# A change to a kernel

A Trainium2 kernel in raw Bass. Each change is traced through the code before it is run; then its result is given, and at the end why.

## The inputs

From the reference program:

~~~python
kernel_name = 'mk_seq_postln_d1_jaxref_r8_70a0e4'
~~~

The reference program's inputs, by name, type and shape:

~~~text
L0_attn_states: float32 [8, 256, 128]
L0_attn_Wq: float32 [128, 1024]
L0_attn_bq: float32 [1024]
L0_attn_Wk: float32 [128, 1024]
L0_attn_bk: float32 [1024]
L0_attn_Wv: float32 [128, 1024]
L0_attn_bv: float32 [1024]
L0_attn_Wo: float32 [1024, 128]
L0_attn_bo: float32 [128]
L0_ffn_centroids: float32 [8, 128]
L0_ffn_ln_g: float32 [8, 128]
L0_ffn_ln_b: float32 [8, 128]
L0_ffn_w1: float32 [8, 512, 128]
L0_ffn_b1: float32 [8, 512]
L0_ffn_w2: float32 [8, 128, 512]
L0_ffn_b2: float32 [8, 128]
~~~

## The kernel

This version passes the check below. Parts that the changes do not touch are left out, as marked.

~~~python
import math
from contextlib import ExitStack
import concourse.bass as bass
from concourse import mybir
from concourse.alu_op_type import AluOpType as ALU
ACT = mybir.ActivationFunctionType
AX = mybir.AxisListType
F32 = mybir.dt.float32
F32R = mybir.dt.float32r
BF16 = mybir.dt.bfloat16
F16 = mybir.dt.float16
I32 = mybir.dt.int32
U32 = mybir.dt.uint32
P = 128
EPS = 1e-5
BLOCK_TILES = 4
BLOCK = BLOCK_TILES * P
PAD_TILES = 8
ROW = P + 4
ALPHA, TOKEN, MEAN, RSTD = P, P + 1, P + 2, P + 3
LOADS = 12
RING = 4
PROB_FACTOR = 16.0
VALUE_FACTOR = 4096.0
def work_plan(first):
    plan = []
    for i in range(8):
        if i == 0:
            plan.append(("xT", 0))
        if i == 6 and not first:
            plan.append(("x1T", 0))
        plan += [("q", i), ("k", i)]
        if i == 3 and not first:
            plan.append(("proj", 0))
        if i >= 3 or not first:
# ... lines 36 to 43 left out
TAIL_PLAN = [("ctxT", 0), ("proj", 0), ("ctxT", 1), ("ctxT", 2), ("attn", 0), ("x1T", 0), ("aff", 0),
             ("rank", 0), ("count", 0)]
WORK_BANKS = 3
def attention_moe(nc, x, Wq, bq, Wk, bk, Wv, bv, Wo, bo, cen, ln_g, ln_b, w1, b1, w2, b2, out):
    B, S, D = x.shape
    HD = Wq.shape[1]
    E, F, _ = w1.shape
    N = B * S
    DH = 64
    C = HD // P
    BLOCKS = N // BLOCK
    FK = F // P
    TILES = N // P + E - 1
    DV = DH + 1
    WBC = F + FK + 2
    SLOTS = E * N + PAD_TILES * P
    assert (S, D, DH * 2, C, BLOCK) == (2 * P, P, P, 8, 2 * S)
    slots = nc.dram_tensor("slots", [SLOTS, ROW], F32, kind="Internal").ap()
    x_rows = x.rearrange("b s d -> (b s) d")
    out_rows = out.rearrange("b s d -> (b s) d")
    with ExitStack() as ctx:
        def sb(name, shape, dt=F32):
            return ctx.enter_context(nc.sbuf_tensor(name, shape, dt))
        def sem(name):
            return ctx.enter_context(nc.semaphore(name))
        ps_scores = ctx.enter_context(nc.psum_tensor("ps_scores", [P, 3, 512], F32))
        ps_ctx = ctx.enter_context(nc.psum_tensor("ps_ctx", [P, 2, 512], F32))
        ps_work = ctx.enter_context(nc.psum_tensor("ps_work", [P, WORK_BANKS, 512], F32))
# ... lines 72 to 74 left out
        before = sb("before", [P, P], BF16)
# ... lines 76 to 83 left out
        small_rows = sb("small_rows", [P, P])
        small = sb("small", [P, P])
        bv_parts = sb("bv_parts", [64, HD], F32R)
        b2_all = sb("b2_all", [P, E, D])
        x_in = sb("x_in", [P, BLOCK_TILES, D])
        x_res = sb("x_res", [P, BLOCK_TILES, D])
        xT_hi = sb("xT_hi", [P, BLOCK], F32R)
        xT_lo = sb("xT_lo", [P, BLOCK], F32R)
        w_hi = [sb(f"w_hi{n}", [P, HD], F32R) for n in range(4)]
        w_lo = [sb(f"w_lo{n}", [P, HD], F32R) for n in range(4)]
        w2T = sb("w2T", [P, E * F])
        qT, kT, v32 = (w2T[:, n * 2 * BLOCK:(n + 1) * 2 * BLOCK].rearrange("p (a c) -> p a c", a=2) for n in range(3))
        v_hi = sb("v_hi", [P, BLOCK_TILES, 2 * C, DV], F16)
        v_lo = sb("v_lo", [P, BLOCK_TILES, 2 * C, DH], F16)
        p_hi = sb("p_hi", [P, 2, 3 * BLOCK], F16)
        p_lo = sb("p_lo", [P, 2, 3 * BLOCK], F16)
        log_factor = sb("log_factor", [P, 1])
        probs = sb("probs", [P, 2, 3 * BLOCK])
        rden = sb("rden", [P, 2, BLOCK_TILES, 1])
        ctxn = sb("ctxn", [P, 2, BLOCK_TILES, 2, DH])
        cT_hi = sb("cT_hi", [P, C, BLOCK], F32R)
        cT_lo = sb("cT_lo", [P, C, BLOCK], F32R)
        aT = sb("aT", [P, BLOCK])
        bv_row = v32[0:1].rearrange("p a c -> p (a c)")
        y = sb("y", [P, BLOCK_TILES, D])
        stats = sb("stats", [P, BLOCK_TILES, 6])
        mv = sb("mv", [P, BLOCK_TILES, 2])
        var_eps = sb("var_eps", [P, BLOCK_TILES, 1])
        minus_half = sb("minus_half", [P, BLOCK_TILES, 1])
        rstd = sb("rstd", [P, BLOCK_TILES, 1])
        pay = sb("pay", [P, BLOCK_TILES, ROW])
        x1T = sb("x1T", [P, BLOCK])
        cenT = sb("cenT", [P, E])
        aff = sb("aff", [P, BLOCK_TILES, E])
        top = sb("top", [P, BLOCK_TILES, 8])
        top_at = sb("top_at", [P, BLOCK_TILES, 8], U32)
        top_f = sb("top_f", [P, BLOCK_TILES, 1])
        exp_neg = sb("exp_neg", [P, BLOCK_TILES, 1])
        exp_one = sb("exp_one", [P, BLOCK_TILES, 1])
        chosen = sb("chosen", [P, BLOCK_TILES, E], BF16)
        seen = sb("seen", [P, E], BF16)
        block_sum = sb("block_sum", [P, E, 1])
        slot8 = sb("slot8", [P, BLOCK_TILES, E])
        slot8c = sb("slot8c", [P, BLOCK_TILES, E])
        slot_f = sb("slot_f", [P, BLOCK_TILES, 1])
        slot_i = sb("slot_i", [P, BLOCK_TILES], U32)
        token_f = sb("token_f", [P, BLOCK_TILES, 1])
        w1n = sb("w1n", [P, E * FK, D])
        w2n = sb("w2n", [P, E, F])
        wb = sb("wb", [P, E * WBC])
        stage = wb[:, 0:4 * HD]
        n_e = sb("n_e", [P, E])
        over = sb("over", [P, E, 16])
# ... lines 137 to 148 left out
        def over_weights(side, parts, width):
            at = taken[side]
            taken[side] += parts * width
            return free[side][:, at:taken[side]].rearrange("p (a d) -> p a d", a=parts)
# ... lines 153 to 168 left out
        ident_ready = sem("ident_ready")
        w_hi_ready = sem("w_hi_ready")
        x_loaded = sem("x_loaded")
        xres_loaded = sem("xres_loaded")
        wproj_loaded = [sem(f"wproj_loaded{n}") for n in range(4)]
        qk_bias_loaded = sem("qk_bias_loaded")
        bv_loaded = sem("bv_loaded")
        bv_cleared = sem("bv_cleared")
        small_loaded = sem("small_loaded")
        wffn_loaded = sem("wffn_loaded")
        small_turned = sem("small_turned")
        small_ready = sem("small_ready")
        slots_filled = sem("slots_filled")
        wproj_split = sem("wproj_split")
        pool_step = sem("pool_step")
        dve_step = sem("dve_step")
# ... lines 185 to 229 left out
        def work(s, kind, i=0):
            plan = TAIL_PLAN if isinstance(s, str) else first_plan if isinstance(s, int) and s == 0 else steady_plan
            k = plan.index((kind, i))
            bank = bank_of(plan, k)
            n = sum(bank_of(plan, j) == bank for j in range(k + 1))
            if plan is not first_plan:
                n = n + bank_uses(first_plan, bank)
            if plan is steady_plan:
                n = n + (s - 1) * bank_uses(steady_plan, bank)
            if plan is TAIL_PLAN:
                n = n + (BLOCKS - 1) * bank_uses(steady_plan, bank)
            return bank, n
        def bank_of(plan, k):
            return (k - (plan.index(("k", 7)) if plan is not TAIL_PLAN else -1)) % WORK_BANKS
        def bank_uses(plan, bank):
            return sum(bank_of(plan, j) == bank for j in range(len(plan)))
        def last_keys(s):
            for plan in (first_plan, steady_plan):
                assert [bank_of(plan, j) for j in range(plan.index(("k", 7)), len(plan))].count(0) == 1
            return 0, bank_uses(first_plan, 0) + (s - 1) * bank_uses(steady_plan, 0)
        def wait(eng, s, value):
            if isinstance(value, int) and value <= 0:
                return
            eng.wait_ge(s, value)
        def table_row(n, engine, most):
            _, values = nc.values_load_multi_w_load_instructions(
                table[0:1, n, 0:TILES], engines=(engine,), min_val=0, max_val=most,
                skip_runtime_bounds_check_because="the table's values are clamped to the experts' and slots' ranges")
            return values
        BQ, BK, BO, B1, LG, LB, CEN = 0, C, 2 * C, 2 * C + 1, 2 * C + 1 + E * FK, 2 * C + 1 + E * FK + E, 2 * C + 1 + E * FK + 2 * E
        SMALL = CEN + E
        N_SMALL = 5
        BODY_LINKS = 35
        block = ctx.enter_context(nc.Block())
        @block.sync
        def _(sp):
            def x_tiles(s):
                return x_rows[bass.ds(s * BLOCK, BLOCK), :].rearrange("(t p) d -> p t d", p=P)
            sp.dma_start(x_in[:], x_tiles(0)).then_inc(x_loaded, 16)
            for n, w in enumerate((Wq, Wk, Wv)):
                sp.dma_start(stage[:, n * HD:(n + 1) * HD], w).then_inc(wproj_loaded[n], 16)
                if n == 0:
                    sp.dma_start(bv_row, bv.rearrange("(o n) -> o n", o=1)).then_inc(bv_loaded, 16)
            sp.dma_start(stage[:, 3 * HD:4 * HD].rearrange("p (c d) -> p c d", c=C),
                         Wo.rearrange("(c p) d -> p c d", p=P)).then_inc(wproj_loaded[3], 16)
            sp.wait_ge(exp_done, 2)
            sp.dma_start(w1n[:].rearrange("p (e k) d -> p e k d", e=E),
# ... lines 277 to 287 left out
            def body(s):
                b, n = work(s - 1, "xT")
                sp.wait_ge(work_drained[b], n)
                sp.dma_start(x_in[:], x_tiles(s)).then_inc(x_loaded, 16)
                wait(sp, y_ready, s - 1)
                sp.dma_start(x_res[:], x_tiles(s - 1)).then_inc(xres_loaded, 16)
# ... lines 294 to 301 left out
            def load_weights(j):
                if j >= RING:
                    sp.wait_ge(hT_ready, FK * (j - RING + 1))
                sp.dma_start(wst[:, j % RING, :], wb[:, bass.ds(experts[j] * WBC, WBC)]).then_inc(wst_loaded[j % RING], 16)
            def load_rows(j):
                if j >= LOADS:
                    sp.wait_ge(stored[j % LOADS], 16 * (j // LOADS))
                sp.dma_start(xg[:, j % LOADS, :], slots[bass.ds(rows[j], P), :]).then_inc(slots_loaded[j % LOADS], 16)
# ... lines 310 to 320 left out
        def _(pool):
            count = [0]
            def link(ins):
                count[0] += 1
                ins.then_inc(pool_step, 1)
                pool.wait_ge(pool_step, count[0])
            pool.memset(small_rows[:], 0.0).then_inc(memset_done, 1)
            link(pool.memset(ident[:], 0.0))
            pool.affine_select(out=ident[:], in_=ident[:], compare_op=ALU.not_equal, fill=1.0, base=0,
                               pattern=[[-1, P]], channel_multiplier=1).then_inc(ident_ready, 1)
            pool.memset(bv_parts[:].bitcast(F32), 0.0).then_inc(bv_cleared, 1)
            link(pool.memset(fill[:], 0.0))
            link(pool.iota(fill[:].bitcast(I32)[:, TOKEN:TOKEN + 1], pattern=[[0, 1]], base=N, channel_multiplier=1))
# ... lines 334 to 355 left out
            def mask(g, par):
                for part, (start, end, step) in enumerate(((0, 2 * BLOCK, S), (2 * BLOCK, 3 * BLOCK, P))):
                    pool.wait_ge(exp_done, 2 * g + part + 1)
                    v = probs[:, par, start:end].rearrange("p (n q) -> p n q", q=step)[:, :, 0:P]
                    pool.tensor_tensor(v, v, seen_keys[:].unsqueeze(1).broadcast_to([P, 4, P]),
                                       ALU.mult).then_inc(probs_masked, 1)
            def root(b, inner):
                pool.wait_ge(var_ready, 2 * b + inner + 1)
                pool.tensor_tensor(pay[:, :, RSTD:RSTD + 1] if inner else rstd[:], var_eps[:], minus_half[:],
                                   ALU.pow).then_inc(rstd_ready, 1)
            def scatter(b):
                pool.wait_ge(slot_ready, b + 1)
                pool.sem_inc(scatter_begun, 1)
                for t in range(BLOCK_TILES):
                    pool.indirect_dma_start(slots, bass.IndirectOffsetOnAxis(ap=slot_i[:, t:t + 1], axis=0),
                                            pay[:, t, :], None, bounds_check=SLOTS - 1,
                                            oob_is_err=False).then_inc(scattered, 16)
            def body(s, steady=True):
                first = isinstance(s, int) and s == 0
                for i in range(8):
                    if i or not first:
                        mask(8 * s - 1 + i, (i + 1) % 2)
                    if i == 1 and steady:
                        root(s - 2, 1)
                    if i == 2 and steady:
                        scatter(s - 2)
                    if i == 4 and not first:
                        root(s - 1, 0)
            body(0, False)
# ... lines 385 to 402 left out
        def _(act):
            def tanh_qk(s, i):
                par = i % 2
                for kind, dst, base in (("q", qT, BQ), ("k", kT, BK)):
                    b, n = work(s, kind, i)
                    act.wait_ge(work_filled[b], n)
                    act.activation(dst[:, par, :], ps_work[:, b, :], ACT.Tanh,
                                   bias=small[:, base + i:base + i + 1]).then_inc(work_drained[b], 1)
            def tanh_v(s, u):
                b, n = work(s, "v", u)
                act.wait_ge(work_filled[b], n)
                wait(act, v_split, 8 * s + u - 1)
                act.activation(v32[:, u % 2, :], ps_work[:, b, :], ACT.Tanh).then_inc(work_drained[b], 1)
            def high_probs(g, par):
                for part, cols in enumerate((slice(0, 2 * BLOCK), slice(2 * BLOCK, 3 * BLOCK))):
                    act.wait_ge(probs_masked, 2 * g + part + 1)
                    act.copy(p_hi[:, par, cols], probs[:, par, cols]).then_inc(p_hi_ready, 1)
            def exp_scores(g, par):
                act.wait_ge(scores_ready, g + 1)
                ps = ps_scores[:].rearrange("p b c -> p (b c)")
                for cols in (slice(0, 2 * BLOCK), slice(2 * BLOCK, 3 * BLOCK)):
                    act.activation(probs[:, par, cols], ps[:, cols], ACT.Exp, scale=DH ** -0.5,
                                   bias=log_factor[:]).then_inc(exp_done, 1)
            def tanh_out(s):
                b, n = work(s, "proj")
                act.wait_ge(work_filled[b], n)
                act.activation(aT[:], ps_work[:, b, :], ACT.Tanh, bias=small[:, BO:BO + 1]).then_inc(work_drained[b], 1)
            def copy_x1T(s):
                b, n = work(s, "x1T")
                act.wait_ge(work_filled[b], n)
                act.copy(x1T[:], ps_work[:, b, :]).then_inc(work_drained[b], 1)
            def exp_gate(blk):
                act.wait_ge(top_ready, blk + 1)
                act.activation(exp_neg[:], top[:, :, 0:1], ACT.Exp, scale=-1.0).then_inc(expneg_ready, 1)
            def body(s, first=False):
                for i in range(8):
                    if i or not first:
                        exp_scores(8 * s - 1 + i, (i + 1) % 2)
                    if i == 6 and not first:
                        copy_x1T(s)
                    tanh_qk(s, i)
                    if i == 0 and first:
                        act.wait_ge(small_turned, 2)
                        act.copy(small[:, 2 * C:SMALL], ps_ctx[:, 1, 2 * C:SMALL]).then_inc(small_ready, 1)
                        act.wait_ge(small_ready, 2)
                    if i == 3 and not first:
                        tanh_out(s)
                    if i or not first:
                        high_probs(8 * s - 1 + i, (i + 1) % 2)
                    if i < 2:
                        tanh_v(s, 2 * i)
                        tanh_v(s, 2 * i + 1)
                    if 2 <= i <= 5:
                        tanh_v(s, i + 2)
                    if i == 7 and not first:
                        exp_gate(s - 1)
            act.wait_ge(memset_done, 1)
            act.dma_start(small_rows[BQ:BQ + C, :], bq.rearrange("(c p) -> c p", p=P)).then_inc(qk_bias_loaded, 16)
            act.dma_start(small_rows[BK:BK + C, :], bk.rearrange("(c p) -> c p", p=P)).then_inc(qk_bias_loaded, 16)
            for n in range(2):
                act.wait_ge(wproj_loaded[n], 16)
                act.copy(w_hi[n][:], stage[:, n * HD:(n + 1) * HD]).then_inc(w_hi_ready, 1)
            for row, n, src in ((BO, 1, bo.rearrange("(c p) -> c p", p=P)), (B1, E * FK, b1.rearrange("e (k p) -> (e k) p", p=P)),
                                (LG, E, ln_g), (LB, E, ln_b), (CEN, E, cen)):
                act.dma_start(small_rows[row:row + n, :], src).then_inc(small_loaded, 16)
            act.wait_ge(small_turned, 1)
            act.copy(small[:, 0:2 * C], ps_ctx[:, 0, 0:2 * C]).then_inc(small_ready, 1)
            act.wait_ge(wproj_loaded[2], 16)
            act.copy(w_hi[2][:], stage[:, 2 * HD:3 * HD]).then_inc(w_hi_ready, 1)
            act.wait_ge(small_ready, 1)
            act.wait_ge(consts_ready, 2)
            body(0, True)
            with act.Fori(1, BLOCKS) as s:
                body(s)
            exp_scores(8 * BLOCKS - 1, 1)
            high_probs(8 * BLOCKS - 1, 1)
            wbv = wb[:].rearrange("p (e c) -> p e c", e=E)
            def drain_turned(n):
                act.wait_ge(turned, n + 1)
                dst = wbv[:, n, 0:F] if n < E else w2T[:, (n - E) * F:(n - E + 1) * F]
                act.copy(dst, ps_scores[:, n % 3, :]).then_inc(turn_drained, 1)
            for n in range(5):
                drain_turned(n)
            tanh_out("tail")
            for n in range(5, 11):
                drain_turned(n)
            copy_x1T("tail")
            for n in range(11, 16):
                drain_turned(n)
            exp_gate(BLOCKS - 1)
            def relu(j):
                act.wait_ge(h_filled, j + 1)
                for k in range(FK):
                    act.activation(hT[:, j % 2, k * P:(k + 1) * P], ps_scores[:, j % 2, k * P:(k + 1) * P], ACT.Relu,
                                   bias=wst[:, j % RING, F + k:F + k + 1]).then_inc(hT_ready, 1)
            def twice(j):
                act.wait_ge(slots_loaded[j % LOADS], 16 * (j // LOADS + 1))
                act.mul(xx[:, j % RING, :], xg[:, j % LOADS, 0:D], 2.0).then_inc(twice_ready, 1)
            def deviation(j):
                act.wait_ge(mvout_ready, j + 1)
                act.activation(sd3[:, j % 2, :], mv3[:, j % 2, 1:2], ACT.Sqrt, bias=eps[:]).then_inc(sdout_ready, 1)
            for j in range(TILES + 3):
                if j < TILES:
                    relu(j)
                    twice(j)
                if 2 <= j < TILES + 2:
                    deviation(j - 2)
        @block.vector
        def _(dve):
            before_piece, in_piece = [0], [0]
            def link(ins):
                in_piece[0] += 1
                ins.then_inc(dve_step, 1)
                dve.wait_ge(dve_step, before_piece[0] + in_piece[0])
            def low_weights(n):
                dve.wait_ge(w_hi_ready, n + 1)
                dve.tensor_tensor(w_lo[n][:], stage[:, n * HD:(n + 1) * HD], w_hi[n][:],
                                  ALU.subtract).then_inc(wproj_split, 1)
            def split_xT(s):
                b, n = work(s, "xT")
                dve.wait_ge(work_filled[b], n)
                link(dve.tensor_copy(xT_hi[:], ps_work[:, b, :]))
                dve.tensor_tensor(xT_lo[:], ps_work[:, b, :], xT_hi[:], ALU.subtract).then_inc(work_drained[b], 1)
            def normalise(g, par):
                dve.wait_ge(ctx_ready, g + 1)
                c = ps_ctx[:, :, 0:BLOCK_TILES * DV].rearrange("p h (t e) -> p h t e", e=DV)
                link(dve.reciprocal(rden[:], c[:, :, :, DH:DV]))
                dve.tensor_tensor(ctxn[:, par].rearrange("p t h d -> p h t d"), c[:, :, :, 0:DH],
                                  rden[:].broadcast_to([P, 2, BLOCK_TILES, DH]), ALU.mult).then_inc(ctx_normed, 1)
            def low_probs(g, par):
                for part, cols in enumerate((slice(0, 2 * BLOCK), slice(2 * BLOCK, 3 * BLOCK))):
                    dve.wait_ge(p_hi_ready, 2 * g + part + 1)
                    dve.tensor_tensor(p_lo[:, par, cols], probs[:, par, cols], p_hi[:, par, cols],
                                      ALU.subtract).then_inc(probs_ready, 1)
            def split_v(s, u):
                b, n = work(s, "v", u)
                t, heads = u % 4, slice(u // 4 * C, (u // 4 + 1) * C)
                dve.wait_ge(work_drained[b], n)
                src, hi = v32[:, u % 2, :].rearrange("p (h d) -> p h d", d=DH), v_hi[:, t, heads, 0:DH]
                link(dve.tensor_scalar(hi, src, VALUE_FACTOR, None, ALU.mult))
                dve.scalar_tensor_tensor(out=v_lo[:, t, heads, :], in0=src, scalar=VALUE_FACTOR, in1=hi,
                                         op0=ALU.mult, op1=ALU.subtract).then_inc(v_split, 1)
            def split_cT(s, i, c):
                b, n = work(s, "ctxT", i)
                dve.wait_ge(work_filled[b], n)
                link(dve.tensor_copy(cT_hi[:, c, :], ps_work[:, b, :]))
                dve.tensor_tensor(cT_lo[:, c, :], ps_work[:, b, :], cT_hi[:, c, :], ALU.subtract).then_inc(work_drained[b], 1)
            def residual_1(s, blk):
                b, n = work(s, "attn")
# ... lines 552 to 564 left out
            def layer_norm_1(blk):
                dve.wait_ge(rstd_ready, 2 * blk + 1)
                wait(dve, scattered, 16 * BLOCK_TILES * blk)
                for t in range(BLOCK_TILES):
                    last = dve.tensor_scalar(pay[:, t, 0:D], y[:, t, :], mv[:, t, 0:1], rstd[:, t, :],
                                             ALU.subtract, ALU.mult)
                last.then_inc(x1_ready, 1)
            def inner_stats(blk):
                dve.wait_ge(x1_ready, blk + 1)
                for t in range(BLOCK_TILES):
                    last = dve.bn_stats(stats[:, t, :], pay[:, t, 0:D])
                link(last)
                dve.sem_inc(wait_taken, 1)
                for t in range(BLOCK_TILES):
                    last = dve.bn_aggr(mv[:, t, :], stats[:, t, :])
                link(last)
                dve.tensor_copy(pay[:, :, MEAN:MEAN + 1], mv[:, :, 0:1])
                dve.tensor_scalar(var_eps[:], mv[:, :, 1:2], EPS, None, ALU.add).then_inc(var_ready, 1)
# ... lines 583 to 600 left out
            def take_ranks(s):
                b, n = work(s, "rank")
                dve.wait_ge(work_filled[b], n)
                dve.tensor_tensor(slot8[:], ps_work[:, b, 0:BLOCK_TILES * E].rearrange("p (t e) -> p t e", e=E),
                                  region[:].unsqueeze(1).broadcast_to([P, BLOCK_TILES, E]),
                                  ALU.add).then_inc(work_drained[b], 1)
            def place(s, blk):
                dve.wait_ge(rstd_ready, 2 * blk + 2)
                dve.wait_ge(expneg_ready, blk + 1)
                link(dve.tensor_scalar(exp_one[:], exp_neg[:], 1.0, None, ALU.add))
                dve.reciprocal(pay[:, :, ALPHA:ALPHA + 1], exp_one[:])
                dve.tensor_copy(pay[:].bitcast(I32)[:, :, TOKEN:TOKEN + 1], token_f[:])
                b, n = work(s, "rank")
                dve.wait_ge(work_drained[b], n)
                link(dve.tensor_tensor(slot8c[:], slot8[:], chosen[:], ALU.mult))
                link(dve.tensor_reduce(slot_f[:], slot8c[:], AX.X, ALU.add))
                dve.tensor_copy(slot_i[:].unsqueeze(2), slot_f[:]).then_inc(slot_ready, 1)
                dve.tensor_scalar(token_f[:], token_f[:], float(BLOCK), None, ALU.add)
                if not isinstance(s, str):
                    link(dve.tensor_reduce(block_sum[:], chosen[:].rearrange("p t e -> p e t"), AX.X, ALU.add))
                    dve.tensor_tensor(seen[:].unsqueeze(2), seen[:].unsqueeze(2), block_sum[:], ALU.add).then_inc(seen_ready, 1)
            def body(s, first=False, steady=True):
                for i in range(8):
                    if i == 0:
                        if first:
                            dve.wait_ge(bv_cleared, 1)
                            dve.wait_ge(bv_loaded, 16)
                            link(dve.tensor_copy(bv_parts[0:1, :], bv_row))
                            dve.tensor_tensor(bv_parts[32:33, :], bv_row, bv_parts[0:1, :],
                                              ALU.subtract).then_inc(wproj_split, 1)
                            low_weights(0)
                        split_xT(s)
                        if steady:
                            take_ranks(s - 1)
                    if i == 0 and first:
                        low_weights(1)
                        low_weights(2)
                    if i == 2 and first:
                        dve.wait_ge(wproj_loaded[3], 16)
                        src = stage[:, 3 * HD:4 * HD]
                        link(dve.tensor_copy(w_hi[3][:], src))
                        dve.tensor_tensor(w_lo[3][:], src, w_hi[3][:], ALU.subtract).then_inc(wproj_split, 1)
                        dve.wait_ge(small_ready, 2)
                        dve.tensor_copy(cenT[:], small[:, CEN:CEN + E])
                        dve.memset(seen[:], 0.0).then_inc(seen_ready, 1)
                    if i >= 2 or not first:
                        normalise(8 * s - 2 + i, i % 2)
                    if i >= 3 or not first:
                        split_cT(s, i, (i + 5) % 8)
                    if i == 5 and not first:
                        layer_norm_1(s - 1)
                    if i or not first:
                        low_probs(8 * s - 1 + i, (i + 1) % 2)
                    if i < 2:
                        split_v(s, 2 * i)
                        split_v(s, 2 * i + 1)
                    if 2 <= i <= 5:
                        split_v(s, i + 2)
                    if not first:
                        if i == 4:
                            residual_1(s, s - 1)
                        if i == 6:
                            choose(s, s - 1)
                    if i == 0 and steady:
                        inner_stats(s - 2)
                    if i == 1 and steady:
                        place(s - 1, s - 2)
            body(0, first=True, steady=False)
            body(1, steady=False)
            before_loop = in_piece[0]
            with dve.Fori(2, BLOCKS) as s:
                before_piece[0], in_piece[0] = before_loop + (s - 2) * BODY_LINKS, 0
                body(s)
                assert in_piece[0] == BODY_LINKS, in_piece[0]
            before_piece[0], in_piece[0] = before_loop + (BLOCKS - 2) * BODY_LINKS, 0
            take_ranks(BLOCKS - 1)
            normalise(8 * BLOCKS - 2, 0)
            split_cT("tail", 0, C - 3)
            inner_stats(BLOCKS - 2)
            low_probs(8 * BLOCKS - 1, 1)
            place(BLOCKS - 1, BLOCKS - 2)
            split_cT("tail", 1, C - 2)
            normalise(8 * BLOCKS - 1, 1)
            split_cT("tail", 2, C - 1)
            wbv = wb[:].rearrange("p (e c) -> p e c", e=E)
            dve.tensor_copy(wbv[:, :, F:F + FK], small[:, B1:B1 + E * FK].rearrange("p (e k) -> p e k", e=E))
            dve.tensor_copy(wbv[:, :, F + FK:F + FK + 1], small[:, LG:LG + E].unsqueeze(2))
            dve.tensor_copy(wbv[:, :, F + FK + 1:F + FK + 2], small[:, LB:LB + E].unsqueeze(2))
            residual_1("tail", BLOCKS - 1)
            layer_norm_1(BLOCKS - 1)
            inner_stats(BLOCKS - 1)
            choose("tail", BLOCKS - 1)
            take_ranks("tail")
            place("tail", BLOCKS - 1)
            b, n = work("tail", "count")
            dve.wait_ge(work_filled[b], n)
            link(dve.tensor_copy(n_e[:], ps_work[:, b, 0:E]))
            link(dve.tensor_tensor(over[:], n_e[:].unsqueeze(2).broadcast_to([P, E, 16]),
                                   thresholds[:].unsqueeze(1).broadcast_to([P, E, 16]), ALU.is_gt))
            link(dve.tensor_reduce(tiles_e[:].unsqueeze(2), over[:], AX.X, ALU.add))
            link(dve.tensor_tensor(ends8[:], upto[:], tiles_e[:].unsqueeze(1).broadcast_to([P, E, E]), ALU.mult))
            link(dve.tensor_reduce(ends[:].unsqueeze(2), ends8[:], AX.X, ALU.add))
            link(dve.tensor_tensor(past[:], tile_ids[:].unsqueeze(2).broadcast_to([P, TILES, E]),
                                   ends[:].unsqueeze(1).broadcast_to([P, TILES, E]), ALU.is_ge))
            dve.tensor_reduce(exp_of[:].unsqueeze(2), past[:], AX.X, ALU.add)
            link(dve.tensor_tensor(past_t[:], past[:], tiles_e[:].unsqueeze(1).broadcast_to([P, TILES, E]), ALU.mult))
            link(dve.tensor_reduce(skipped[:].unsqueeze(2), past_t[:], AX.X, ALU.add))
            link(dve.tensor_tensor(row_of[:], tile_ids[:], skipped[:], ALU.subtract))
            link(dve.tensor_scalar(row_of2[:], row_of[:], float(P), None, ALU.mult))
            dve.tensor_scalar(table[:, 0, 0:TILES], exp_of[:], float(E - 1), None, ALU.min)
# ... lines 711 to 713 left out
            def norm_in(j):
                q = j % LOADS
                dve.wait_ge(slots_loaded[q], 16 * (j // LOADS + 1))
                dve.tensor_scalar(nrm[:, j % 2, :], xg[:, q, 0:D], xg[:, q, MEAN:MEAN + 1], xg[:, q, RSTD:RSTD + 1],
                                  ALU.subtract, ALU.mult).then_inc(nrm_ready, 1)
            def scale_in(j):
                p, w = j % 2, wst[:, j % RING, :]
                dve.wait_ge(nT_filled, j + 1)
                dve.wait_ge(wst_loaded[j % RING], 16 * (j // RING + 1))
                dve.tensor_scalar(hin[:, p, :], ps_work[:, p, 0:P], w[:, F + FK:F + FK + 1],
                                  w[:, F + FK + 1:F + FK + 2], ALU.mult, ALU.add).then_inc(hin_ready, 1)
            dve.wait_ge(table_ready, 1)
            experts = table_row(0, mybir.EngineType.DVE, E - 1)
            def add_b2(j):
                e = experts[j]
                dve.wait_ge(f_filled, j + 1)
                dve.tensor_tensor(fy[:, j % 2, :], ps_down[j % 2],
                                  b2_all[:].rearrange("p e d -> p (e d)")[:, bass.ds(e * D, D)],
                                  ALU.add).then_inc(f_drained, 1)
            def residual(j):
                dve.wait_ge(f_drained, j + 1)
                dve.wait_ge(twice_ready, j + 1)
                dve.scalar_tensor_tensor(out=fz[:, j % 2, :], in0=fy[:, j % 2, :],
                                         scalar=xg[:, j % LOADS, ALPHA:ALPHA + 1], in1=xx[:, j % RING, :],
                                         op0=ALU.mult, op1=ALU.add).then_inc(fz_ready, 1)
            def stats_out(j):
                dve.wait_ge(fz_ready, j + 1)
                dve.bn_stats(st3[:, j % 2, :], fz[:, j % 2, :]).then_inc(st3_ready, 1)
            def moments_out(j):
                dve.wait_ge(st3_ready, j + 1)
                dve.bn_aggr(mv3[:, j % 2, :], st3[:, j % 2, :]).then_inc(mvout_ready, 1)
            def inverse_out(j):
                dve.wait_ge(sdout_ready, j + 1)
                dve.reciprocal(rs3[:, j % 2, :], sd3[:, j % 2, :]).then_inc(rs3_ready, 1)
            def norm_out(j):
                p = j % 2
                dve.wait_ge(rs3_ready, j + 1)
                if j >= RING:
                    dve.wait_ge(stored[(j - RING) % LOADS], 16 * ((j - RING) // LOADS + 1))
                dve.tensor_scalar(fin[:, j % RING, :], fz[:, p, :], mv3[:, p, 0:1], rs3[:, p, :], ALU.subtract,
                                  ALU.mult).then_inc(fin_ready, 1)
            for j in range(-2, TILES + 3):
# ... lines 756 to 759 left out
        @block.tensor
        def _(pe):
            def fill_work(s, kind, i=0):
                b, n = work(s, kind, i)
                wait(pe, work_drained[b], n - 1)
                return b
            def transposes(b, tiles):
                for t in range(BLOCK_TILES):
                    last = pe.transpose(ps_work[:, b, t * P:(t + 1) * P], tiles[t], ident[:])
                last.then_inc(work_filled[b], 1)
            def product3(o, lhs, rhs, start=True, stop=True):
                pe.matmul(o, lhs[0], rhs[0], start=start, stop=False)
                pe.matmul(o, lhs[0], rhs[1], start=False, stop=False)
                return pe.matmul(o, lhs[1], rhs[0], start=False, stop=stop)
            def turn_x(s):
                pe.wait_ge(x_loaded, 16 * (s + 1))
                b = fill_work(s, "xT")
                transposes(b, [x_in[:, t, :] for t in range(BLOCK_TILES)])
            def drained(s, kind, i=0):
                b, n = work(s, kind, i)
                pe.wait_ge(work_drained[b], n)
            def project_qk(s, i):
                for w, kind in enumerate(("q", "k")):
                    if isinstance(s, int) and i == 0:
                        pe.wait_ge(wproj_split, w + 2)
                    b = fill_work(s, kind, i)
                    if i == 0:
                        drained(s, "xT")
                    cols = slice(i * P, (i + 1) * P)
                    product3(ps_work[:, b, :], (w_hi[w][:, cols], w_lo[w][:, cols]),
                             (xT_hi[:], xT_lo[:])).then_inc(work_filled[b], 1)
            def project_v(s, u):
                if isinstance(s, int) and s == 0 and u == 0:
                    pe.wait_ge(wproj_split, 4)
                    pe.wait_ge(consts_ready, 2)
                b = fill_work(s, "v", u)
                t, half = u % 4, u // 4
                toks, cols = slice(t * P, (t + 1) * P), slice(half * 512, (half + 1) * 512)
                pe.matmul(ps_work[:, b, :], ones_rows[:], bv_parts[:, cols], start=True, stop=False)
                product3(ps_work[:, b, :], (xT_hi[:, toks], xT_lo[:, toks]), (w_hi[2][:, cols], w_lo[2][:, cols]),
                         start=False).then_inc(work_filled[b], 1)
            def scores(g, par, s, i):
                if isinstance(s, str):
                    for kind in "qk":
                        b, n = work(BLOCKS - 1, kind, 7)
                        pe.wait_ge(work_drained[b], n)
                elif i:
                    drained(s, "q", i - 1)
                    drained(s, "k", i - 1)
                else:
                    drained_before(s)
                wait(pe, exp_done, 2 * g)
                def second_tiles(hh):
                    rows = slice(hh * DH, (hh + 1) * DH)
                    for bb in range(2):
                        o, at = bb * S + P, hh * S + bb * P
                        last = pe.matmul(ps_scores[:, 2, at:at + P], kT[rows, par, o:o + P], qT[rows, par, o:o + P],
                                         start=True, stop=True)
                    return last
                second_tiles(0).then_inc(head_scored, 1)
                for bb in range(2):
                    o = bb * S
                    for hh in range(2):
                        rows = slice(hh * DH, (hh + 1) * DH)
                        pe.matmul(ps_scores[:, hh, o:o + S], kT[rows, par, o:o + P], qT[rows, par, o:o + S],
                                  start=True, stop=True)
                pe.wait_ge(head_scored, g + 1)
                second_tiles(1).then_inc(scores_ready, 1)
            def drained_before(s):
                b, n = last_keys(s)
                pe.wait_ge(work_drained[b], n)
            def contexts(g, par, pair, split=None):
                pe.wait_ge(probs_ready, 2 * (g + 1))
                wait(pe, ctx_normed, g)
                for bb in range(2):
                    if split is not None:
                        pe.wait_ge(v_split, split + 2 * (bb + 1))
                    for hh in range(2):
                        h = 2 * pair + hh
                        first, second = hh * BLOCK + bb * S, 2 * BLOCK + hh * S + bb * P
                        for qt, kt, at in ((0, 0, first), (1, 0, first + P), (1, 1, second)):
                            cols, tok = slice(at, at + P), 2 * bb + kt
                            o = ps_ctx[:, hh, (2 * bb + qt) * DV:(2 * bb + qt + 1) * DV]
                            pe.matmul(o, p_hi[:, par, cols], v_hi[:, tok, h, :], start=(kt == 0), stop=False)
                            pe.matmul(o[:, 0:DH], p_hi[:, par, cols], v_lo[:, tok, h, :], start=False, stop=False)
                            last = pe.matmul(o, p_lo[:, par, cols], v_hi[:, tok, h, :], start=False,
                                             stop=(kt == qt))
                last.then_inc(ctx_ready, 1)
            def turn_ctx(s, i, g, par):
                pe.wait_ge(ctx_normed, g + 1)
                b = fill_work(s, "ctxT", i)
                transposes(b, [ctxn[:, par, t].rearrange("p h d -> p (h d)") for t in range(BLOCK_TILES)])
            def project_out(s, chunks=range(C)):
                b = fill_work(s, "proj") if chunks[0] == 0 else work(s, "proj")[0]
                for c in chunks:
                    if c >= C - 3 and isinstance(s, str):
                        drained(s, "ctxT", c - (C - 3))
                    if c == 0 and not isinstance(s, str):
                        drained(s, "ctxT", 2)
                    cols = slice(c * P, (c + 1) * P)
                    last = product3(ps_work[:, b, :], (w_hi[3][:, cols], w_lo[3][:, cols]),
                                    (cT_hi[:, c, :], cT_lo[:, c, :]), start=(c == 0), stop=(c == C - 1))
                if c == C - 1:
                    last.then_inc(work_filled[b], 1)
            def turn_attn(s):
                drained(s, "proj")
                b = fill_work(s, "attn")
                transposes(b, [aT[:, t * P:(t + 1) * P] for t in range(BLOCK_TILES)])
            def turn_x1(s, blk):
                pe.wait_ge(x1_ready, blk + 1)
                b = fill_work(s, "x1T")
                transposes(b, [pay[:, t, 0:D] for t in range(BLOCK_TILES)])
            def affinities(s):
                drained(s, "x1T")
                b = fill_work(s, "aff")
                for t in range(BLOCK_TILES):
                    last = pe.matmul(ps_work[:, b, t * E:(t + 1) * E], x1T[:, t * P:(t + 1) * P], cenT[:],
                                     start=True, stop=True)
                last.then_inc(work_filled[b], 1)
            def ranks(s, blk):
                pe.wait_ge(chosen_ready, blk + 1)
                pe.wait_ge(seen_ready, blk + 1)
                b = fill_work(s, "rank")
                o = ps_work[:, b, 0:BLOCK_TILES * E]
                pe.matmul(o, before[:], chosen[:].rearrange("p t e -> p (t e)"), start=True, stop=False)
                pe.matmul(o, ones[:], seen[:].unsqueeze(1).broadcast_to([P, BLOCK_TILES, E]), start=False, stop=False)
                for t in range(BLOCK_TILES - 1):
                    later = BLOCK_TILES - 1 - t
                    last = pe.matmul(o[:, (t + 1) * E:], ones[:], chosen[:, t:t + 1, :].broadcast_to([P, later, E]),
                                     start=False, stop=(later == 1))
                last.then_inc(work_filled[b], 1)
            def body(s, first=False):
                for i in range(8):
                    if i or not first:
                        scores(8 * s - 1 + i, (i + 1) % 2, s, i)
                    if i == 0:
                        turn_x(s)
                        if not first:
                            contexts(8 * s - 2, 0, C - 2)
                    if i == 6 and not first:
                        turn_x1(s, s - 1)
                    project_qk(s, i)
                    if i == 0 and first:
                        pe.wait_ge(small_loaded, 16 * N_SMALL)
                        pe.transpose(ps_ctx[:, 1, 0:P], small_rows[:], ident[:]).then_inc(small_turned, 1)
                    if i >= 2 or (i and not first):
                        if i == 2 and first:
                            pe.wait_ge(small_ready, 2)
                        contexts(8 * s - 2 + i, i % 2, (i - 2) % 8, {2: 8 * s, 6: 8 * s + 4}.get(i))
                    if i == 3 and not first:
                        project_out(s)
                    if i >= 3 or not first:
                        turn_ctx(s, i, 8 * s - 3 + i, (i + 1) % 2)
                    if i < 2:
                        project_v(s, 2 * i)
                        project_v(s, 2 * i + 1)
                    if 2 <= i <= 5:
                        project_v(s, i + 2)
                    if not first:
                        if i == 4:
                            turn_attn(s)
                        if i == 6:
                            affinities(s)
                        if i == 7:
                            ranks(s, s - 1)
            pe.wait_ge(ident_ready, 1)
            pe.wait_ge(qk_bias_loaded, 32)
            pe.transpose(ps_ctx[:, 0, 0:2 * C], small_rows[0:2 * C, :], ident[0:2 * C, 0:2 * C]).then_inc(small_turned, 1)
            body(0, True)
            pe.wait_ge(wproj_split, 5)
            with pe.Fori(1, BLOCKS) as s:
                body(s)
            def turn_weights(n):
                pe.wait_ge(exp_done, 16 * BLOCKS)
                if n >= 3:
                    pe.wait_ge(turn_drained, n - 2)
                for k in range(FK):
                    src = w1n[:, n * FK + k, :] if n < E else w2n[:, n - E, k * P:(k + 1) * P]
                    last = pe.transpose(ps_scores[:, n % 3, k * P:(k + 1) * P], src, ident[:])
                last.then_inc(turned, 1)
            scores(8 * BLOCKS - 1, 1, "tail", 0)
            contexts(8 * BLOCKS - 2, 0, C - 2)
            turn_ctx("tail", 0, 8 * BLOCKS - 3, 1)
            project_out("tail", range(2))
            turn_ctx("tail", 1, 8 * BLOCKS - 2, 0)
            project_out("tail", range(2, C - 2))
            contexts(8 * BLOCKS - 1, 1, C - 1)
            project_out("tail", range(C - 2, C - 1))
            pe.wait_ge(wffn_loaded, 48)
            for n in range(0, 3):
                turn_weights(n)
            turn_ctx("tail", 2, 8 * BLOCKS - 1, 1)
            for n in range(3, 5):
# ... lines 953 to 969 left out
            def turn_n(j):
                pe.wait_ge(nrm_ready, j + 1)
                if j >= 2:
                    pe.wait_ge(hin_ready, j - 1)
                pe.transpose(ps_work[:, j % 2, 0:P], nrm[:, j % 2, :], ident[:]).then_inc(nT_filled, 1)
            def up(j):
                pe.wait_ge(hin_ready, j + 1)
                if j >= 2:
                    pe.wait_ge(hT_ready, FK * (j - 1))
                for k in range(FK):
                    last = pe.matmul(ps_scores[:, j % 2, k * P:(k + 1) * P], wst[:, j % RING, k * P:(k + 1) * P],
                                     hin[:, j % 2, :], start=True, stop=True)
                last.then_inc(h_filled, 1)
            def down(j):
                e = experts[j]
                pe.wait_ge(hT_ready, FK * (j + 1))
                if j >= 2:
                    pe.wait_ge(f_drained, j - 1)
                for k in range(FK):
                    last = pe.matmul(ps_down[j % 2], hT[:, j % 2, k * P:(k + 1) * P],
                                     w2T[:, bass.ds(e * F + k * P, D)], start=(k == 0), stop=(k == FK - 1))
                last.then_inc(f_filled, 1)
            pe.wait_ge(turn_drained, 2 * E)
# ... lines 993 to 1001 left out
_INS = ['L0_attn_states', 'L0_attn_Wq', 'L0_attn_bq', 'L0_attn_Wk', 'L0_attn_bk', 'L0_attn_Wv', 'L0_attn_bv',
        'L0_attn_Wo', 'L0_attn_bo', 'L0_ffn_centroids', 'L0_ffn_ln_g', 'L0_ffn_ln_b', 'L0_ffn_w1', 'L0_ffn_b1',
        'L0_ffn_w2', 'L0_ffn_b2']
_OUTS = [((8, 256, 128), 'float32')]
def kernel(**inputs):
# ... lines 1007 to 1012 left out
    for name in _INS:
        a = _np.ascontiguousarray(inputs[name])
        arrays[f"in_{name}_dram"] = a
        args.append(nc.dram_tensor(f"in_{name}_dram", a.shape, _mybir.dt.from_np(a.dtype), kind="ExternalInput").ap())
    for i, (shape, dtype) in enumerate(_OUTS):
        dt = _mybir.dt.from_np(_np.dtype(dtype))
        args.append(nc.dram_tensor(f"out_{i}_dram", shape, dt, kind="ExternalOutput").ap())
# ... lines 1020 to 1024 left out
~~~

## The check

Each version is built for the chip and then run in the instruction-level simulator with its race detector on. The run must end, and the outputs must be finite and agree with the reference within bounds. A version can fail by a data race, a semaphore race, a deadlock, NaN or inf, wrong values, a read of memory that it has not written, or a refusal by the build. The simulator fills memory that was never written with NaN and refuses most reads of bytes that still belong to an earlier tile.

## Change 1, to the kernel above

~~~diff
--- before.py
+++ after.py
@@ -104,7 +104,7 @@
         cT_hi = sb("cT_hi", [P, C, BLOCK], F32R)
         cT_lo = sb("cT_lo", [P, C, BLOCK], F32R)
         aT = sb("aT", [P, BLOCK])
-        bv_row = v32[0:1].rearrange("p a c -> p (a c)")
+        bv_row = w2T[0:1, 6 * BLOCK:6 * BLOCK + HD]
         y = sb("y", [P, BLOCK_TILES, D])
         stats = sb("stats", [P, BLOCK_TILES, 6])
         mv = sb("mv", [P, BLOCK_TILES, 2])
@@ -445,6 +445,8 @@
                         act.wait_ge(small_turned, 2)
                         act.copy(small[:, 2 * C:SMALL], ps_ctx[:, 1, 2 * C:SMALL]).then_inc(small_ready, 1)
                         act.wait_ge(small_ready, 2)
+                        for n in range(3):
+                            high_weights(n, 1)
                     if i == 3 and not first:
                         tanh_out(s)
                     if i or not first:
@@ -459,16 +461,18 @@
             act.wait_ge(memset_done, 1)
             act.dma_start(small_rows[BQ:BQ + C, :], bq.rearrange("(c p) -> c p", p=P)).then_inc(qk_bias_loaded, 16)
             act.dma_start(small_rows[BK:BK + C, :], bk.rearrange("(c p) -> c p", p=P)).then_inc(qk_bias_loaded, 16)
-            for n in range(2):
+            def high_weights(n, half):
+                cols = slice(half * (HD // 2), (half + 1) * (HD // 2))
                 act.wait_ge(wproj_loaded[n], 16)
-                act.copy(w_hi[n][:], stage[:, n * HD:(n + 1) * HD]).then_inc(w_hi_ready, 1)
+                act.copy(w_hi[n][:, cols], stage[:, n * HD:(n + 1) * HD][:, cols]).then_inc(w_hi_ready, 1)
+            high_weights(0, 0)
+            high_weights(1, 0)
             for row, n, src in ((BO, 1, bo.rearrange("(c p) -> c p", p=P)), (B1, E * FK, b1.rearrange("e (k p) -> (e k) p", p=P)),
                                 (LG, E, ln_g), (LB, E, ln_b), (CEN, E, cen)):
                 act.dma_start(small_rows[row:row + n, :], src).then_inc(small_loaded, 16)
+            high_weights(2, 0)
             act.wait_ge(small_turned, 1)
             act.copy(small[:, 0:2 * C], ps_ctx[:, 0, 0:2 * C]).then_inc(small_ready, 1)
-            act.wait_ge(wproj_loaded[2], 16)
-            act.copy(w_hi[2][:], stage[:, 2 * HD:3 * HD]).then_inc(w_hi_ready, 1)
             act.wait_ge(small_ready, 1)
             act.wait_ge(consts_ready, 2)
             body(0, True)
@@ -514,9 +518,15 @@
                 in_piece[0] += 1
                 ins.then_inc(dve_step, 1)
                 dve.wait_ge(dve_step, before_piece[0] + in_piece[0])
-            def low_weights(n):
-                dve.wait_ge(w_hi_ready, n + 1)
-                dve.tensor_tensor(w_lo[n][:], stage[:, n * HD:(n + 1) * HD], w_hi[n][:],
+            def low_weights(n, half):
+                dve.wait_ge(w_hi_ready, 3 * half + n + 1)
+                cols = slice(half * (HD // 2), (half + 1) * (HD // 2))
+                dve.tensor_tensor(w_lo[n][:, cols], stage[:, n * HD:(n + 1) * HD][:, cols], w_hi[n][:, cols],
+                                  ALU.subtract).then_inc(wproj_split, 1)
+            def split_bv(half):
+                cols = slice(half * (HD // 2), (half + 1) * (HD // 2))
+                link(dve.tensor_copy(bv_parts[0:1, cols], bv_row[:, cols]))
+                dve.tensor_tensor(bv_parts[32:33, cols], bv_row[:, cols], bv_parts[0:1, cols],
                                   ALU.subtract).then_inc(wproj_split, 1)
             def split_xT(s):
                 b, n = work(s, "xT")
@@ -623,18 +633,19 @@
                 for i in range(8):
                     if i == 0:
                         if first:
-                            dve.wait_ge(bv_cleared, 1)
-                            dve.wait_ge(bv_loaded, 16)
-                            link(dve.tensor_copy(bv_parts[0:1, :], bv_row))
-                            dve.tensor_tensor(bv_parts[32:33, :], bv_row, bv_parts[0:1, :],
-                                              ALU.subtract).then_inc(wproj_split, 1)
-                            low_weights(0)
+                            low_weights(0, 0)
                         split_xT(s)
                         if steady:
                             take_ranks(s - 1)
                     if i == 0 and first:
-                        low_weights(1)
-                        low_weights(2)
+                        low_weights(1, 0)
+                        low_weights(2, 0)
+                        dve.wait_ge(bv_cleared, 1)
+                        dve.wait_ge(bv_loaded, 16)
+                        split_bv(0)
+                        split_bv(1)
+                        for n in range(3):
+                            low_weights(n, 1)
                     if i == 2 and first:
                         dve.wait_ge(wproj_loaded[3], 16)
                         src = stage[:, 3 * HD:4 * HD]
@@ -678,9 +689,9 @@
             split_cT("tail", 0, C - 3)
             inner_stats(BLOCKS - 2)
             low_probs(8 * BLOCKS - 1, 1)
-            place(BLOCKS - 1, BLOCKS - 2)
             split_cT("tail", 1, C - 2)
             normalise(8 * BLOCKS - 1, 1)
+            place(BLOCKS - 1, BLOCKS - 2)
             split_cT("tail", 2, C - 1)
             wbv = wb[:].rearrange("p (e c) -> p e c", e=E)
             dve.tensor_copy(wbv[:, :, F:F + FK], small[:, B1:B1 + E * FK].rearrange("p (e k) -> p e k", e=E))
@@ -780,8 +791,8 @@
                 pe.wait_ge(work_drained[b], n)
             def project_qk(s, i):
                 for w, kind in enumerate(("q", "k")):
-                    if isinstance(s, int) and i == 0:
-                        pe.wait_ge(wproj_split, w + 2)
+                    if isinstance(s, int) and s == 0 and i in (0, C // 2):
+                        pe.wait_ge(wproj_split, w + 1 if i == 0 else 8)
                     b = fill_work(s, kind, i)
                     if i == 0:
                         drained(s, "xT")
@@ -789,8 +800,8 @@
                     product3(ps_work[:, b, :], (w_hi[w][:, cols], w_lo[w][:, cols]),
                              (xT_hi[:], xT_lo[:])).then_inc(work_filled[b], 1)
             def project_v(s, u):
-                if isinstance(s, int) and s == 0 and u == 0:
-                    pe.wait_ge(wproj_split, 4)
+                if isinstance(s, int) and s == 0 and u in (0, 4):
+                    pe.wait_ge(wproj_split, 4 if u == 0 else 8)
                     pe.wait_ge(consts_ready, 2)
                 b = fill_work(s, "v", u)
                 t, half = u % 4, u // 4
@@ -926,7 +937,7 @@
             pe.wait_ge(qk_bias_loaded, 32)
             pe.transpose(ps_ctx[:, 0, 0:2 * C], small_rows[0:2 * C, :], ident[0:2 * C, 0:2 * C]).then_inc(small_turned, 1)
             body(0, True)
-            pe.wait_ge(wproj_split, 5)
+            pe.wait_ge(wproj_split, 9)
             with pe.Fori(1, BLOCKS) as s:
                 body(s)
             def turn_weights(n):
~~~

### Trace

**Step 1. The hunks.**
- `bv_row` moves from `v32[0:1]` to `w2T[0:1, 6 * BLOCK:6 * BLOCK + HD]`.
- ACT `body` gains three `high_weights(n, 1)` calls at i = 0 of the first block.
- The ACT prologue splits the `w_hi` copies into halves; `w_hi_ready` now counts 6 instead of 3.
- DVE gets `low_weights(n, half)` and `split_bv(half)`; `wproj_split` is renumbered.
- DVE `body(0)` does the half-0 weights, then the bias, then the half-1 weights.
- In the DVE tail, `place(BLOCKS - 1, BLOCKS - 2)` moves after `split_cT("tail", 1, ...)` and `normalise(8 * BLOCKS - 1, 1)`.
- PE waits on `wproj_split` become w+1 or 8, 4 or 8, and 9.

**Step 2. Bounds and owner of the new `bv_row`.** Output (8, 256, 128) gives N = 2048 and BLOCKS = 4; HD = 1024 and BLOCK = 512. `qT`, `kT`, `v32` take columns 0..1023, 1024..2047 and 2048..3071 of `w2T`; the new row is 3072..4095. The PE tail waits `turn_drained, 2 * E` while ACT drains n = 0..15, so E = 8. A drain copies a 512-wide bank into an F-wide slot, so F = 512 and `w2T` has 4096 columns. The row ends exactly at the end. Its bytes come from the SP DMA into the same name, and DVE waits `dve.wait_ge(bv_loaded, 16)`. The printed later writer is `drain_turned` for n = 14, 15, which follows PE's `turned`, itself after PE's wait for 9 on `wproj_split`. `tanh_v` writes only `v32`, so the later bias read no longer meets it. No conflict.

**Step 3. `w_hi_ready` order.** ACT issues (0,0), (1,0), (2,0), giving 1, 2, 3; then in body(0) (0,1), (1,1), (2,1), giving 4, 5, 6. DVE waits `3 * half + n + 1`: 1, 2, 3 and 4, 5, 6. The Trainium skill's PSUM page states that the ScalarE and VectorE queues are strict FIFO and that engine-attached updates fire on completion, so each count names its copy. Each copy is also preceded by `act.wait_ge(wproj_loaded[n], 16)`. `high_weights` is defined below `body` in the same function, but before `body(0, True)` is called, so the name resolves.

**Step 4. `wproj_split` order.** DVE increments: (0,0)=1, (1,0)=2, (2,0)=3, `split_bv(0)`=4, `split_bv(1)`=5, half 1 = 6, 7, 8, `w_lo[3]`=9.
- q at i = 0 waits 1 and reads `w_hi[0]`, `w_lo[0]` columns 0..127. k waits 2.
- i = 1..3 read up to column 511, still half 0. i = 4 starts at column 512 and waits 8.
- v with u = 0..3 has half = 0: bias and weight columns 0..511, wait 4, covering (2,0) and the first bias half. u = 4 needs 512..1023 and waits 8.
- The loop waits 9, which covers `w_hi[3]` and `w_lo[3]`.

In the loop `s` is not an int, so no wait is repeated there; 9 covers everything.

**Step 5. Do half-1 writes collide with half-0 reads?** While PE reads columns 0..511, ACT writes `w_hi[n][:, 512:1024]` and DVE writes the same columns of `w_lo`. The bytes are disjoint. Likewise `bv_parts` half 1 against the u = 0 matmul over half 0. `bv_cleared` is still waited for before `split_bv`, so rows 0 and 32 are not overwritten by the memset. Clean.

**Step 6. Operands and same-engine order in `split_bv`.** The copy is `link`ed, so the subtract reads `bv_parts[0:1, cols]` after completion. Both subtract inputs start at partition 0; only the output is at 32, so the two-quadrant hazard in the Trainium skill's VectorE page does not apply. One extra link lands in body(0), and `before_loop = in_piece[0]` takes it in. `BODY_LINKS` is asserted for the steady body only, which gains none.

**Step 7. Is there a cycle in the first block?** DVE (0,0) needs `w_hi_ready` 1 from the ACT prologue. `split_xT` needs PE `turn_x`, which has no weight wait. `low_weights(2, 0)` needs 3: ACT makes it after `wproj_loaded[2]`, an SP load that precedes SP's `exp_done` wait. Half 1 needs ACT past `tanh_qk(0, 0)` and `small_turned` 2. PE gives those after q and k at i = 0 (waits 1 and 2, both done by DVE earlier) and the `small_loaded` transpose. ACT's small DMAs are issued before it blocks. PE then waits 4 at `project_v(0, 0)`, needing only `bv_loaded` and `bv_cleared`. `tanh_v(0, 0)` comes after `high_weights`, which wait only on loads. `split_v` follows DVE's half 1, while `tanh_v` for u = 0, 1 has a wait value of 0 or less. PE's 8 at i = 2 (u = 4) and i = 4 is reached by DVE within i = 0. There is no cycle.

**Step 8. `stage` lifetime.** Half 1 is read a little later, still before 9 on `wproj_split`. The printed overwrites of `wb` are the tail drains by ACT, after `turned`, and the tail copies by DVE itself. PE's wait for 9 precedes the turns, so these are ordered.

**Step 9. Does moving `place` create a cycle?** `split_cT("tail", 1)` needs PE `turn_ctx("tail", 1, 8 * BLOCKS - 2, 0)`: `ctx_normed` 31, given by the earlier `normalise(30, 0)`, and a free bank. `normalise(31, 1)` needs `contexts(31, 1)`: `probs_ready` 64 from `low_probs(31, 1)`, issued earlier, and `ctx_normed` 31. The PE's `project_out` chunks 2..5 before it wait for ctxT 0, drained earlier. None waits for `slot_ready` or `seen_ready`. Pool's tail is left out, but a scatter placed before mask 31 would already block, since `low_probs` precedes `place` in the old order too. Pool need not be past the scatter for these.

**Step 10. Does moving `place` break data?** `normalise` writes `rden` and `ctxn`; `split_cT` writes `cT_hi` and `cT_lo`. `place` uses `exp_neg`, `pay` columns 128 and 129, `slot8`, `chosen`, `seen`, `slot_f`. These are disjoint. `slot8` came from `take_ranks(BLOCKS - 1)`, still earlier. `layer_norm_1(BLOCKS - 1)`, which overwrites `pay`, and `choose("tail", ...)` still follow, and `layer_norm_1` waits `scattered` at 64·3. `rden` is protected by links and queue order as before. Link numbers are assigned in emission order, so the reorder stays consistent.

**Step 11. Left-out lines.** Parts of `choose`, `residual_1`, the Pool and SP tails and `over_weights` are left out; the diff alters none of them, and no printed line puts another buffer on `w2T` columns 3072..4095.

**Step 12. Forecast.** No fault follows from the printed lines. The riskiest new access is the late half-1 weight read at u = 4 and i = 4, closed by the wait for 8 after eight in-order DVE increments. The moved `place` is next, closed by `low_probs(31, 1)` standing ahead of it in both orders. A pass is expected.

Verdict before the run: it passes the check (chance of passing: 91 in 100).

### Result

The version passed the check.

## Why change 1 passed

A near version failed with a data race:

~~~text
RaceCondition: Single-core race (core 0)
WRITE(w2T) without proper synchronization with prior op READ(w2T) which is DVE instruction #9, but this WRITE is only synchronized with DVE instructions through #7.
Prior Instruction I-1532 : DVE TensorTensor wait:S[dve_step]>=3 out=[dt.float32r@bv_parts_set+33280:[[1024, 1], [1, 512]]] in=[dt.float32@w2T_set+2560:[[4096, 1], [1, 512]], dt.float32r@bv_parts_set+512:[[1024, 1], [1, 512]]] op=AluOpType.subtract  update:S[wproj_split]++1
[cut]
~~~

From that version to this one:

~~~diff
--- before.py
+++ after.py
@@ -105,5 +105,5 @@
         cT_lo = sb("cT_lo", [P, C, BLOCK], F32R)
         aT = sb("aT", [P, BLOCK])
-        bv_row = v32[0:1].rearrange("p a c -> p (a c)")
+        bv_row = w2T[0:1, 6 * BLOCK:6 * BLOCK + HD]
         y = sb("y", [P, BLOCK_TILES, D])
         stats = sb("stats", [P, BLOCK_TILES, 6])
~~~

The weak place is the bias row's storage. `split_bv(1)` now runs after `split_bv(0)`, while `project_v(0, 0)` waits for `wproj_split` only up to 4, which is `split_bv(0)`'s subtract, and `(0, 1)` to `(0, 3)` follow with no `wproj_split` wait of their own. `tanh_v` for u = 0 and 1 skips its `v_split` wait, since the values are -1 and 0. So ACT may write `v32[:, 1, :]`, columns 2560 to 3071 of `w2T`, while `split_bv(1)` still reads the row.

`bv_row = w2T[0:1, 6 * BLOCK:6 * BLOCK + HD]` keeps them apart: columns 3072 to 4095 lie past `v32`. The next printed writer there is `drain_turned` for n = 14 and 15, behind PE's wait for 9.

The near version kept the row in `v32[0:1]`. Its message names a read at `w2T_set+2560`, 512 wide, by DVE instruction #9. Counting three weight subtracts, two `split_xT` operations and four `split_bv` operations makes #9 the subtract of `split_bv(1)` and #7 that of `split_bv(0)`. The line of the write is cut, but of the printed later writers of those columns only `tanh_v(0, 1)` is ordered no further than #7: `tanh_v(0, 3)` and the odd u after it wait on `v_split`, and `drain_turned` for n = 13 comes behind PE's wait for 9. The rule, that a write must be ordered after the earlier read, comes from the message.

In the old kernel the whole split came first and gave `wproj_split` 1, below the 4 that the value matmuls awaited.

The trace in hindsight. Step 2 decided it: `tanh_v` writes only `v32`, so the later bias read no longer meets it. Step 4's recount of `wproj_split` (1 to 9) holds and settles the weight halves.

Step 7 is false in "ACT's small DMAs are issued before it blocks": the five `small_loaded` DMAs follow waits on `memset_done` and on `wproj_loaded` 0 and 1. They do precede the wait on `small_turned`, so the finding of no cycle stands.

Steps 9 and 11 rested partly on left-out lines, the Pool tail among them; the pass settles in the simulator the moved `place`. The chip was not run.

To carry over. When a read of a buffer that shares bytes with another is moved later or split in halves, recount which semaphore value the other user's first write really waits for, and check that it covers the last half.
